# First version of a fused layernorm, causal self-attention and LoRA feed-forward kernel, hand-synchronised over five engines with a loop over the sequences

A Trainium2 kernel in raw Bass, reviewed for correctness before it was run.

## The reference

~~~python
import numpy as np
import jax
import jax.numpy as jnp
def _softmax(x, axis=-1):
    return jax.nn.softmax(x, axis=axis)
def _gelu(x):
    return jax.nn.gelu(x, approximate=True)
def _silu(x):
    return jax.nn.silu(x)
def _sigmoid(x):
    return jax.nn.sigmoid(x)
def _layernorm(x, axis=-1, eps=1e-05):
    m = jnp.mean(x, axis=axis, keepdims=True)
    v = jnp.var(x, axis=axis, keepdims=True)
    return (x - m) / jnp.sqrt(v + eps)
def _scatter_add(tgt, idx, src, axis=0):
    return tgt.at[idx].add(src)
def _segment_sum(src, seg, n):
    return jax.ops.segment_sum(src, seg, n)
kernel_name = 'mk_prb_d1_jaxref_r4_e9b5a7'
def setup_inputs(seed: int=0):
    np.random.seed(seed)
    _w = jnp.asarray
    def _L0_attn_setup():
        import jax, jax.numpy as jnp
        import numpy as np
        D_MODEL = 256
        N_HEAD = 16
        SEQ = 512
        BATCH = 2
        key = jax.random.key(seed)
        x = jax.random.normal(key, (BATCH, SEQ, D_MODEL), dtype=jnp.float32)
        return {'x': x}
    _L0_attn_in = _L0_attn_setup()
    def _L0_ffn_setup():
        import jax, jax.numpy as jnp
        import numpy as np
        LORA_DIM = 16
        LORA_TOKEN_INDEX = 1
        B, S, D, H = (4, 512, 256, 1024)
        key = jax.random.key(seed)
        ks = jax.random.split(key, 6)
        x = jax.random.normal(ks[0], (B, S, D), dtype=jnp.float32)
        W1 = jax.random.normal(ks[1], (H, D), dtype=jnp.float32) * 0.02
        b1 = jnp.zeros((H,), dtype=jnp.float32)
        W2 = jax.random.normal(ks[2], (D, H), dtype=jnp.float32) * 0.02
        b2 = jnp.zeros((D,), dtype=jnp.float32)
        scale = jnp.asarray(0.001, dtype=jnp.float32)
        return {'x': x, 'W1': W1, 'b1': b1, 'W2': W2, 'b2': b2, 'scale': scale}
    _L0_ffn_in = _L0_ffn_setup()
    _d = {'L0_attn_x': _L0_attn_in['x'], 'L0_ffn_W1': _L0_ffn_in['W1'], 'L0_ffn_b1': _L0_ffn_in['b1'], 'L0_ffn_W2': _L0_ffn_in['W2'], 'L0_ffn_b2': _L0_ffn_in['b2'], 'L0_ffn_scale': _L0_ffn_in['scale']}
    _x0 = _d['L0_attn_x']
    _d['L0_attn_x'] = jax.random.normal(jax.random.fold_in(jax.random.key(seed), 1), (8, 1024, 256), dtype=_x0.dtype)
    del _x0
    return _d
def reference(L0_attn_x, L0_ffn_W1, L0_ffn_b1, L0_ffn_W2, L0_ffn_b2, L0_ffn_scale):
    def _L0_attn_ref(x):
        import jax, jax.numpy as jnp
        import numpy as np
        D_MODEL = 256
        N_HEAD = 16
        SEQ = 512
        BATCH = 2
        B, S, D = x.shape
        H = N_HEAD
        hd = D // H
        qkv = x.reshape(B, S, H, hd).transpose(0, 2, 1, 3)
        q = k = v = qkv
        w = jnp.einsum('bhqd,bhkd->bhqk', q, k) / jnp.sqrt(jnp.asarray(hd, x.dtype))
        causal = jnp.tril(jnp.ones((S, S), dtype=bool))
        mask_value = jnp.finfo(w.dtype).min
        w = jnp.where(causal[None, None, :, :], w, mask_value)
        w = jax.nn.softmax(w, axis=-1)
        out = jnp.einsum('bhqk,bhkd->bhqd', w, v)
        return out.transpose(0, 2, 1, 3).reshape(B, S, D)
    def _L0_ffn_ref(x, W1, b1, W2, b2, scale):
        import jax, jax.numpy as jnp
        import numpy as np
        LORA_DIM = 16
        LORA_TOKEN_INDEX = 1
        B, S, D, H = (4, 512, 256, 1024)
        Bx, Sx, Dx = x.shape
        Hx = W1.shape[0]
        lt = jax.lax.dynamic_slice_in_dim(x, LORA_TOKEN_INDEX, LORA_DIM, axis=1)
        even = lt[:, ::2, :]
        odd = lt[:, 1::2, :]
        m1 = (even[:, :4, :, None] * odd[:, :4, None, :]).reshape(Bx, Hx, Dx)
        m2 = (even[:, 4:, :, None] * odd[:, 4:, None, :]).reshape(Bx, Dx, Hx)
        h = jnp.einsum('bsd,hd->bsh', x, W1) + scale * jnp.einsum('bsd,bhd->bsh', x, m1) + b1
        h = jax.nn.gelu(h, approximate=False)
        out = jnp.einsum('bsh,oh->bso', h, W2) + scale * jnp.einsum('bsh,boh->bso', h, m2) + b2
        return out
    x = L0_attn_x
    xn = _layernorm(x, axis=-1)
    x = x + _L0_attn_ref(xn) + _L0_ffn_ref(xn, L0_ffn_W1, L0_ffn_b1, L0_ffn_W2, L0_ffn_b2, L0_ffn_scale)
    return x
_drawn_inputs = setup_inputs
def setup_inputs(seed=0):
    import zlib
    import numpy as np
    out = dict(_drawn_inputs(seed))
    spreads = {'L0_ffn_b1': (0.0, 0.313), 'L0_ffn_b2': (0.0, 0.1)}
    factors = {}
    for name, (base, spread) in spreads.items():
        noise = np.random.default_rng([zlib.crc32(name.encode()), seed]).standard_normal(out[name].shape)
        drawn = base * np.exp(spread * noise) if base else spread * noise
        out[name] = jnp.asarray(drawn.astype(out[name].dtype))
    for name, factor in factors.items():
        out[name] = (out[name] * factor).astype(out[name].dtype)
    return out
~~~

## The kernel

A first version; none has passed the check yet.

The kernel computes x + attention(xn) + ffn(xn) for eight sequences, with attention and feed-forward work interleaved on the tensor engine. Scores come from scaled fp16 hi/lo pairs stacked along the contraction. The softmax denominator comes from a ones column beside V. The LoRA outer products are folded into W1 and W2 before the feed-forward matmuls, which run as three float32r passes. The next sequence's layernorm, transposes and loads are prepared during the current one, with counted semaphores ordering every hand-over and a `chain` semaphore ordering dependent vector instructions.

~~~python
from contextlib import ExitStack
import concourse.bass as bass
from concourse import mybir
FP32 = mybir.dt.float32
FP32R = mybir.dt.float32r
FP16 = mybir.dt.float16
I32 = mybir.dt.int32
ALU = mybir.AluOpType
ACT = mybir.ActivationFunctionType
B, S, D, HID = 8, 1024, 256, 1024
P = 128
HEADS, HD = 16, 16
NT = S // P
DT = D // P
MT = HID // P
BANK = 512
GH = 4
GROUPS = HEADS // GH
VW = 32
QSCALE = 1024.0
EXP_SCALE = HD ** -0.5 / QSCALE ** 2
EPS = 1e-5
CHUNK = 512
NLORA = 4
SLOTS = [
    [(0, 0, 512)],
    [(1, 128, 384), (3, 384, 128)],
    [(0, 512, 512)],
    [(2, 256, 256), (6, 768, 256)],
    [(1, 512, 512)],
    [(4, 512, 512)],
    [(2, 512, 512)],
    [(5, 640, 384), (7, 896, 128)],
    [(3, 512, 512)],
]
NS = len(SLOTS)
HALF0_DONE = 4
SLOTS_SEQ = NS * GROUPS
LEAD = 2
RING = 3
assert all(sum(n for _, _, n in segs) == BANK for segs in SLOTS)
assert sum(n for segs in SLOTS for _, _, n in segs) == sum(S - P * kb for kb in range(NT))
def columns(slot):
    at = 0
    for kb, q0, n in SLOTS[slot]:
        yield kb, q0, n, at, q0 == kb * P
        at += n
DIAG = [any(c[4] for c in columns(i)) for i in range(NS)]
DIAG_BEFORE = [sum(DIAG[:i]) for i in range(NS + 1)]
DIAG_GROUP = DIAG_BEFORE[NS]
def masks_until(slot):
    return slot // NS * DIAG_GROUP + DIAG_BEFORE[slot % NS]
TILES_0, TILES = 2 * LEAD, 2 * SLOTS_SEQ
MASKS_0, MASKS = masks_until(LEAD), DIAG_GROUP * GROUPS
FFN_CHUNKS = S // CHUNK
XT_USES = 4
TB = CHUNK // P
USES_0 = XT_USES
USES = FFN_CHUNKS * (MT + TB) + 2 * GROUPS + XT_USES
GELUS = FFN_CHUNKS * MT
STACK_DMAS = 3 * GH
PAIR_DMAS = 2 * DT
CONST_DMAS = 3
CHAIN = 45
CHAIN_0 = 16
def attention_ffn(nc, x, w1t, w2t, b1, b2, scale, out):
    ctx = ExitStack()
    with ctx:
        def sb(name, shape, dt=FP32):
            return ctx.enter_context(nc.sbuf_tensor(name, shape, dt))
        def pb(name, shape):
            return ctx.enter_context(nc.psum_tensor(name, shape, FP32))
        def sem(name):
            return ctx.enter_context(nc.semaphore(name))
        pair_dram = nc.dram_tensor("pair_dram", [B, HEADS, 2, HD, S], FP16, kind="Internal").ap()
        even_dram = nc.dram_tensor("even_dram", [B, 2 * NLORA, D], FP32, kind="Internal").ap()
        q_stack = sb("q_stack", [P, 2, 2, S], FP16)
        k_stack = sb("k_stack", [P, 2, GH, S], FP16)
        probs = sb("probs", [P, RING, GH, BANK])
        v_ones = sb("v_ones", [P, NT, HEADS, VW])
        xn = sb("xn", [P, NT, D])
        xt_w2 = sb("xt_w2", [P, DT * S])
        xt = xt_w2[:, :].rearrange("p (t s) -> p t s", t=DT)
        w2 = xt_w2[:, :].rearrange("p (t o) -> p t o", t=MT)
        w1 = sb("w1", [P, DT, HID])
        xt_hi = sb("xt_hi", [P, DT, S], FP32R)
        xt_lo = sb("xt_lo", [P, DT, S], FP32R)
        xt_pair = sb("xt_pair", [P, 2, DT, S], FP16)
        w1_hi = sb("w1_hi", [P, DT, HID], FP32R)
        w1_lo = sb("w1_lo", [P, DT, HID], FP32R)
        w2_hi = sb("w2_hi", [P, MT, D], FP32R)
        w2_lo = sb("w2_lo", [P, MT, D], FP32R)
        gelu = sb("gelu", [P, 2, CHUNK])
        g_hi = sb("g_hi", [P, MT, CHUNK], FP32R)
        g_lo = sb("g_lo", [P, MT, CHUNK], FP32R)
        even = sb("even", [P, 2 * NLORA, D])
        odd = sb("odd", [P, DT, 2 * NLORA])
        acc = sb("acc", [P, NT, D])
        o_sb = sb("o_sb", [P, 2, BANK])
        rden = sb("rden", [P, TB, GH, 1])
        o_norm = sb("o_norm", [P, TB, GH * HD])
        stats = sb("stats", [P, NT, 6])
        mean_var = sb("mean_var", [P, NT, 2])
        var_eps = sb("var_eps", [P, NT, 1])
        rstd = sb("rstd", [P, NT, 1])
        newton = sb("newton", [P, NT, 1])
        ident = sb("ident", [P, P])
        b1_sb = sb("b1_sb", [P, MT])
        b2_sb = sb("b2_sb", [P, D])
        scale_sb = sb("scale_sb", [P, 1])
        scores = pb("scores", [P, 2, 2 * BANK])
        o_ps = pb("o_ps", [P, 2, BANK])
        work = pb("work", [P, 2, BANK])
        consts_in = sem("consts_in")
        b1_in = sem("b1_in")
        ident_zero, ident_made = sem("ident_zero"), sem("ident_made")
        stack_zeroed, v_ones_made = sem("stack_zeroed"), sem("v_ones_made")
        x_in, acc_in, w1_in, w2_in = sem("x_in"), sem("acc_in"), sem("w1_in"), sem("w2_in")
        stacks_in = [sem("stacks_in0"), sem("stacks_in1")]
        even_out, even_in, pair_out, out_stored = sem("even_out"), sem("even_in"), sem("pair_out"), sem("out_stored")
        scores_ready, exp_done, masked, pv_done = sem("scores_ready"), sem("exp_done"), sem("masked"), sem("pv_done")
        o_evac = [sem("o_evac0"), sem("o_evac1")]
        work_ready = sem("work_ready")
        work_free = [sem("work_free0"), sem("work_free1")]
        g_split = sem("g_split")
        w1_ready, w2_ready = sem("w1_ready"), sem("w2_ready")
        xn_ready, pair_ready, xt_split, v_ready = sem("xn_ready"), sem("pair_ready"), sem("xt_split"), sem("v_ready")
        acc_done = sem("acc_done")
        chain = sem("chain")
        block = ctx.enter_context(nc.Block())
        def over_sequences(eng, sequence):
            with eng.Fori(0, B - 1) as b:
                sequence(b, False)
            sequence(B - 1, True)
        def worked_out(eng, value):
            return value if isinstance(value, int) else eng.to_reg(value)
        @block.sync
        def _(sp):
            def load_x(b):
                sp.dma_start(xn[:, :, :], x[b, :, :].rearrange("(t p) d -> p t d", p=P)).then_inc(x_in, 16)
            def load_acc(b):
                sp.dma_start(acc[:, :, :], x[b, :, :].rearrange("(t p) d -> p t d", p=P)).then_inc(acc_in, 16)
            def exchange_even(b):
                sp.dma_start(even_dram[b, :, :], xn[1:1 + 4 * NLORA:2, 0, :]).then_inc(even_out, 16)
                sp.wait_ge(even_out, 16 * b + 16)
                sp.dma_start(even[:, :, :], even_dram[b, :, :].partition_broadcast(P)).then_inc(even_in, 16)
            def store_pair(b):
                for half in range(2):
                    for t in range(DT):
                        sp.dma_start(pair_dram[b, HEADS // DT * t:HEADS // DT * (t + 1), half, :, :],
                                     xt_pair[:, half, t, :]).then_inc(pair_out, 16)
            def load_stacks(b, g):
                for j in range(GH):
                    rows = slice(64 * (j % 2), 64 * (j % 2) + 4 * HD)
                    head = pair_dram[b, GH * g + j, :, :, :]
                    sp.dma_start(q_stack[rows, g % 2, j // 2, :],
                                 head.rearrange("a c s -> (a c) s").unsqueeze(0).broadcast_to([2, 2 * HD, S]))\
                      .then_inc(stacks_in[g % 2], 16)
                    for half in range(2):
                        rows = slice(64 * (j % 2) + 2 * HD * half, 64 * (j % 2) + 2 * HD * (half + 1))
                        sp.dma_start(k_stack[rows, g % 2, j, :],
                                     head[half, :, :].unsqueeze(0).broadcast_to([2, HD, S]))\
                          .then_inc(stacks_in[g % 2], 16)
            load_x(0)
            load_acc(0)
            sp.dma_start(scale_sb[:, :], scale.partition_broadcast(P)).then_inc(consts_in, 16)
            sp.dma_start(b2_sb[:, :], b2.partition_broadcast(P)).then_inc(consts_in, 16)
            sp.dma_start(b1_sb[:, :], b1).then_inc(b1_in, 16)
            sp.wait_ge(xn_ready, 1)
            exchange_even(0)
            sp.wait_ge(pair_ready, 1)
            store_pair(0)
            sp.wait_ge(pair_out, 16 * PAIR_DMAS)
            sp.wait_ge(stack_zeroed, 1)
            load_stacks(0, 0)
            def sequence(b, last):
                sp.wait_ge(xt_split, b + 1)
                sp.dma_start(w1[:, :, :], w1t.rearrange("(t p) h -> p t h", p=P)).then_inc(w1_in, 16)
                sp.dma_start(w2, w2t.rearrange("(t p) o -> p t o", p=P)).then_inc(w2_in, 16)
                sp.wait_ge(scores_ready, TILES * b + 1)
                load_stacks(b, 1)
                if not last:
                    sp.wait_ge(v_ready, GROUPS * b + GROUPS)
                    load_x(b + 1)
                sp.wait_ge(scores_ready, TILES * b + 2 * NS)
                load_stacks(b, 2)
                if not last:
                    used, normed = worked_out(sp, b + 1), worked_out(sp, b + 2)
                    sp.wait_ge(w2_ready, used)
                    sp.wait_ge(xn_ready, normed)
                    exchange_even(b + 1)
                sp.wait_ge(scores_ready, TILES * b + 4 * NS)
                load_stacks(b, 3)
                if not last:
                    sp.wait_ge(pair_ready, b + 2)
                    stored, scored = worked_out(sp, 16 * PAIR_DMAS * b + 32 * PAIR_DMAS), worked_out(sp, TILES * b + 6 * NS)
                    store_pair(b + 1)
                    sp.wait_ge(pair_out, stored)
                    sp.wait_ge(scores_ready, scored)
                    load_stacks(b + 1, 0)
                sp.wait_ge(acc_done, b + 1)
                sp.dma_start(out[b, :, :].rearrange("(t p) d -> p t d", p=P), acc[:, :, :]).then_inc(out_stored, 16)
                if not last:
                    sp.wait_ge(out_stored, 16 * b + 16)
                    load_acc(b + 1)
            over_sequences(sp, sequence)
            sp.wait_ge(out_stored, 16 * B)
        @block.gpsimd
        def _(pool):
            pool.memset(k_stack[:, :, :, :].rearrange("p a h s -> p (a h s)").bitcast(FP32), 0.0).then_inc(stack_zeroed, 1)
            pool.memset(ident[:, :], 0.0).then_inc(ident_zero, 1)
            pool.memset(v_ones[:, :, :, HD:HD + 1], 1.0)
            pool.memset(v_ones[:, :, :, HD + 1:VW], 0.0).then_inc(v_ones_made, 1)
            pool.wait_ge(ident_zero, 1)
            pool.affine_select(out=ident[:, :], in_=ident[:, :], compare_op=ALU.not_equal, fill=1.0, base=0,
                               pattern=[[-1, P]], channel_multiplier=1).then_inc(ident_made, 1)
            def mask(b, slot):
                i = slot % NS
                if not DIAG[i]:
                    return
                exps = worked_out(pool, TILES * b + 2 * slot + 2)
                pool.wait_ge(ident_made, 1)
                pool.wait_ge(exp_done, exps)
                for _, _, _, at, diagonal in columns(i):
                    if diagonal:
                        blk = probs[:, slot % RING, :, at:at + P]
                        last = pool.affine_select(out=blk, in_=blk, compare_op=ALU.is_ge, fill=0.0, base=0,
                                                  pattern=[[0, GH], [1, P]], channel_multiplier=-1)
                last.then_inc(masked, 1)
            for slot in range(LEAD):
                mask(0, slot)
            def sequence(b, last):
                for slot in range(LEAD, SLOTS_SEQ if last else SLOTS_SEQ + LEAD):
                    mask(b, slot)
            over_sequences(pool, sequence)
        @block.scalar
        def _(act):
            def exps(b, slot):
                for half in range(2):
                    act.wait_ge(scores_ready, TILES * b + 2 * slot + half + 1)
                    act.activation(probs[:, slot % RING, 2 * half:2 * half + 2, :].rearrange("p h q -> p (h q)"),
                                   scores[:, half, :], ACT.Exp, scale=EXP_SCALE).then_inc(exp_done, 1)
            def gelus(b, c):
                for m in range(MT):
                    use = use_of(b, "ffn1", c, m)
                    act.wait_ge(work_ready, USES_0 + USES * b + use + 1)
                    if m >= 2:
                        act.wait_ge(g_split, GELUS * b + MT * c + m - 1)
                    act.activation(gelu[:, m % 2, :], work[:, use % 2, :], ACT.Gelu,
                                   bias=b1_sb[:, m:m + 1]).then_inc(work_free[use % 2], 1)
            for slot in range(LEAD):
                exps(0, slot)
            act.wait_ge(b1_in, 16)
            def sequence(b, last):
                for slot in range(SLOTS_SEQ):
                    if not last or slot + LEAD < SLOTS_SEQ:
                        exps(b, slot + LEAD)
                    if slot in FFN1_AFTER:
                        gelus(b, FFN1_AFTER.index(slot))
            over_sequences(act, sequence)
        @block.tensor
        def _(pe):
            def bank_for(b, use):
                pe.wait_ge(work_free[use % 2], (USES_0 + USES * b) // 2 + use // 2 if isinstance(b, int)
                           else b * (USES // 2) + USES_0 // 2 + use // 2)
                return use % 2
            def score_tile(b, slot, half):
                g, i = slot // NS % GROUPS, slot % NS
                if i == 0 and half == 0:
                    loads = 16 * STACK_DMAS * (slot // NS // 2 + 1)
                    pe.wait_ge(stacks_in[g % 2], 2 * 16 * STACK_DMAS * b + loads)
                for j in (2 * half, 2 * half + 1):
                    for kb, q0, n, at, _ in columns(i):
                        last = pe.matmul(scores[:, half, (j % 2) * BANK + at:(j % 2) * BANK + at + n],
                                         k_stack[:, g % 2, j, kb * P:(kb + 1) * P],
                                         q_stack[:, g % 2, j // 2, q0:q0 + n], start=at == 0, stop=True,
                                         skip_group_check=True)
                last.then_inc(scores_ready, 1)
            def times_v(b, slot):
                g, i = slot // NS, slot % NS
                if i == 0:
                    pe.wait_ge(v_ready, GROUPS * b + g + 1)
                pe.wait_ge(exp_done, TILES * b + 2 * slot + 2)
                if DIAG[i]:
                    pe.wait_ge(masked, MASKS * b + masks_until(slot + 1))
                for kb, q0, n, at, _ in columns(i):
                    half = q0 // BANK
                    if kb == 0 and g:
                        pe.wait_ge(o_evac[half], GROUPS * b + g)
                    for j in range(GH):
                        last = pe.matmul(o_ps[VW * j:VW * (j + 1), half, q0 % BANK:q0 % BANK + n],
                                         v_ones[:, kb, GH * g + j, :], probs[:, slot % RING, j, at:at + n],
                                         start=kb == 0, stop=True, skip_group_check=True)
                last.then_inc(pv_done, 1)
            def ffn1(b, c):
                tok = slice(CHUNK * c, CHUNK * (c + 1))
                if c == 0:
                    pe.wait_ge(w1_ready, b + 1)
                    pe.wait_ge(xt_split, b + 1)
                for m in range(MT):
                    hid = slice(P * m, P * (m + 1))
                    bank = bank_for(b, use_of(b, "ffn1", c, m))
                    passes = [(w, xx, t) for t in range(DT) for w, xx in ((w1_hi, xt_hi), (w1_hi, xt_lo), (w1_lo, xt_hi))]
                    for n, (w, xx, t) in enumerate(passes):
                        last = pe.matmul(work[:, bank, :], w[:, t, hid], xx[:, t, tok],
                                         start=n == 0, stop=n == len(passes) - 1)
                    last.then_inc(work_ready, 1)
            def ffn2(b, c, tb):
                if tb == 0:
                    pe.wait_ge(w2_ready, b + 1)
                    pe.wait_ge(g_split, GELUS * b + MT * (c + 1))
                tok = slice(P * tb, P * (tb + 1))
                bank = bank_for(b, use_of(b, "ffn2", c, tb))
                passes = [(gg, w, m) for m in range(MT) for gg, w in ((g_hi, w2_hi), (g_hi, w2_lo), (g_lo, w2_hi))]
                for n, (gg, w, m) in enumerate(passes):
                    last = pe.matmul(work[:, bank, 0:D], gg[:, m, tok], w[:, m, :],
                                     start=n == 0, stop=n == len(passes) - 1)
                last.then_inc(work_ready, 1)
            def transpose_o(b, g, half):
                pe.wait_ge(o_evac[half], GROUPS * b + g + 1)
                bank = bank_for(b, use_of(b, "o", g, half))
                for t in range(TB):
                    last = pe.transpose(work[:, bank, P * t:P * (t + 1)], o_sb[:, half, P * t:P * (t + 1)], ident[:, :])
                last.then_inc(work_ready, 1)
            def transpose_xn(b, u):
                if isinstance(b, int) and b < 0:
                    bank = u % 2
                    if u >= 2:
                        pe.wait_ge(work_free[bank], u // 2)
                    pe.wait_ge(xn_ready, 1)
                else:
                    bank = bank_for(b, use_of(b, "xn", u))
                    pe.wait_ge(xn_ready, b + 2)
                for t in range(BANK // P):
                    last = pe.transpose(work[:, bank, P * t:P * (t + 1)],
                                        xn[:, 4 * (u % 2) + t, P * (u // 2):P * (u // 2 + 1)], ident[:, :])
                last.then_inc(work_ready, 1)
            pe.wait_ge(ident_made, 1)
            for u in range(XT_USES):
                transpose_xn(-1, u)
            for slot in range(LEAD):
                for half in range(2):
                    if slot:
                        pe.wait_ge(exp_done, 2 * slot + half - 1)
                    score_tile(0, slot, half)
            def sequence(b, last):
                for slot in range(SLOTS_SEQ):
                    ahead = slot + LEAD if not last or slot + LEAD < SLOTS_SEQ else None
                    for half in range(2):
                        if ahead is not None:
                            pe.wait_ge(exp_done, TILES * b + 2 * ahead + half - 1)
                            score_tile(b, ahead, half)
                        if half == 0:
                            times_v(b, slot)
                    for what, *arg in EXTRAS[slot]:
                        if what == "ffn1":
                            ffn1(b, *arg)
                        elif what == "ffn2":
                            ffn2(b, *arg)
                        elif what == "o":
                            transpose_o(b, *arg)
                        elif not last:
                            transpose_xn(b, *arg)
            over_sequences(pe, sequence)
        @block.vector
        def _(dve):
            steps = [0]
            def link(base, ins):
                steps[0] += 1
                ins.then_inc(chain, 1)
                dve.wait_ge(chain, base + steps[0])
            def layernorm(base, b):
                dve.wait_ge(x_in, 16 * b + 16)
                for t in range(NT):
                    ins = dve.bn_stats(stats[:, t, :], xn[:, t, :])
                steps[0] += 1
                ins.then_inc(chain, 1)
                count = worked_out(dve, base + steps[0])
                dve.wait_ge(v_ones_made, 1)
                dve.wait_ge(chain, count)
                for t in range(NT):
                    ins = dve.bn_aggr(mean_var[:, t, :], stats[:, t, :])
                link(base, ins)
                link(base, dve.tensor_scalar(var_eps[:, :, :], mean_var[:, :, 1:2], EPS, None, ALU.add))
                link(base, dve.tensor_scalar(newton[:, :, :].bitcast(I32), var_eps[:, :, :].bitcast(I32), 1, None,
                                             ALU.logical_shift_right))
                link(base, dve.tensor_scalar(rstd[:, :, :].bitcast(I32), newton[:, :, :].bitcast(I32), -1.0,
                                             float(0x5F3759DF), ALU.mult, ALU.add))
                for _ in range(3):
                    link(base, dve.scalar_tensor_tensor(newton[:, :, :], rstd[:, :, :], -0.5, rstd[:, :, :], ALU.mult, ALU.mult))
                    link(base, dve.tensor_tensor(newton[:, :, :], newton[:, :, :], var_eps[:, :, :], ALU.mult))
                    link(base, dve.scalar_tensor_tensor(rstd[:, :, :], newton[:, :, :], 1.5, rstd[:, :, :], ALU.add, ALU.mult))
                for t in range(NT):
                    ins = dve.tensor_scalar(xn[:, t, :], xn[:, t, :], mean_var[:, t, 0:1], rstd[:, t, :],
                                            ALU.subtract, ALU.mult)
                ins.then_inc(xn_ready, 1)
            def evac_xt(ready, u, bank):
                dve.wait_ge(work_ready, ready)
                dve.tensor_copy(xt[:, u // 2, BANK * (u % 2):BANK * (u % 2 + 1)], work[:, bank, :])\
                   .then_inc(work_free[bank], 1)
            def split_pair(base, b, free):
                dve.wait_ge(work_free[1], free)
                dve.wait_ge(work_free[0], free)
                if not (isinstance(b, int) and b == 0):
                    dve.wait_ge(pair_out, 16 * PAIR_DMAS * b)
                link(base, dve.tensor_scalar(xt_pair[:, 0, :, :], xt, QSCALE, None, ALU.mult))
                dve.scalar_tensor_tensor(xt_pair[:, 1, :, :], xt, QSCALE, xt_pair[:, 0, :, :], ALU.mult, ALU.subtract)\
                   .then_inc(pair_ready, 1)
            def split(base, hi, lo, full, done):
                link(base, dve.tensor_copy(hi, full))
                dve.tensor_tensor(lo, full, hi.bitcast(FP32), ALU.subtract).then_inc(done, 1)
            def split_xt(base):
                rows = xt[:, :, 2:2 + 4 * NLORA:2]
                dve.tensor_scalar(odd[:, :, :], rows, scale_sb[:, 0:1], None, ALU.mult)
                split(base, xt_hi[:, :, :], xt_lo[:, :, :], xt, xt_split)
            def copy_v(g):
                dve.tensor_copy(v_ones[:, :, GH * g:GH * (g + 1), 0:HD],
                                xn[:, :, GH * HD * g:GH * HD * (g + 1)].rearrange("p t (h d) -> p t h d", h=GH))\
                   .then_inc(v_ready, 1)
            def weights(base, b):
                dve.wait_ge(w1_in, 16 * b + 16)
                dve.wait_ge(even_in, 16 * b + 16)
                for t in range(DT):
                    for i in range(NLORA):
                        part = w1[:, t, D * i:D * (i + 1)]
                        ins = dve.scalar_tensor_tensor(part, even[:, i, :], odd[:, t, i:i + 1], part, ALU.mult, ALU.add)
                link(base, ins)
                split(base, w1_hi[:, :, :], w1_lo[:, :, :], w1[:, :, :], w1_ready)
                dve.wait_ge(w2_in, 16 * b + 16)
                step = HID // D
                cols = D // NLORA
                w2_v = w2.rearrange("p (c t) o -> p c t o", t=DT)
                for t in range(DT):
                    for i in range(NLORA):
                        part = w2_v[:, :, t, cols * i:cols * (i + 1)]
                        ins = dve.scalar_tensor_tensor(
                            part, even[:, NLORA + i, :].rearrange("p (a c) -> p c a", c=step),
                            odd[:, t, NLORA + i:NLORA + i + 1], part, ALU.mult, ALU.add)
                link(base, ins)
                split(base, w2_hi[:, :, :], w2_lo[:, :, :], w2, w2_ready)
            def evac_o(b, g, half):
                slots = NS * g + (HALF0_DONE if half == 0 else NS)
                dve.wait_ge(pv_done, SLOTS_SEQ * b + slots)
                dve.tensor_copy(o_sb[:, half, :], o_ps[:, half, :]).then_inc(o_evac[half], 1)
            def add_o(base, b, g, half):
                use = use_of(b, "o", g, half)
                dve.wait_ge(work_ready, USES_0 + USES * b + use + 1)
                o_t = work[:, use % 2, :].rearrange("p (t h c) -> p t h c", t=TB, h=GH)
                link(base, dve.reciprocal(rden[:, :, :, :], o_t[:, :, :, HD:HD + 1]))
                norm = o_norm[:, :, :].rearrange("p t (h c) -> p t h c", h=GH)
                ins = dve.tensor_tensor(norm, o_t[:, :, :, 0:HD], rden[:, :, :, :].broadcast_to([P, TB, GH, HD]), ALU.mult)
                ins.then_inc(work_free[use % 2], 1)
                dve.wait_ge(work_free[use % 2], freed(b, use))
                part = acc[:, TB * half:TB * (half + 1), GH * HD * g:GH * HD * (g + 1)]
                return dve.tensor_tensor(part, part, o_norm[:, :, :], ALU.add)
            def freed(b, use):
                return b * (USES // 2) + (USES_0 // 2 + use // 2 + 1)
            def split_gelu(base, b, c):
                for m in range(MT):
                    use = use_of(b, "ffn1", c, m)
                    dve.wait_ge(work_free[use % 2], freed(b, use))
                    split(base, g_hi[:, m, :], g_lo[:, m, :], gelu[:, m % 2, :], g_split)
            def add_ffn(b, c, tb):
                use = use_of(b, "ffn2", c, tb)
                dve.wait_ge(work_ready, USES_0 + USES * b + use + 1)
                part = acc[:, TB * c + tb, :]
                dve.tensor_tensor(part, part, work[:, use % 2, 0:D], ALU.add).then_inc(work_free[use % 2], 1)
            layernorm(0, 0)
            for u in range(XT_USES):
                evac_xt(u + 1, u, u % 2)
            split_pair(0, 0, XT_USES // 2)
            dve.wait_ge(xn_ready, 1)
            for g in range(GROUPS):
                copy_v(g)
            dve.wait_ge(consts_in, 32)
            split_xt(0)
            assert steps[0] == CHAIN_0, steps[0]
            def sequence(b, last):
                steps[0] = 0
                base = CHAIN_0 + CHAIN * b
                dve.wait_ge(xt_split, b + 1)
                weights(base, b)
                dve.wait_ge(acc_in, 16 * b + 16)
                link(base, dve.tensor_tensor(acc[:, :, :], acc[:, :, :], b2_sb[:, :].unsqueeze(1).broadcast_to([P, NT, D]), ALU.add))
                for g in range(GROUPS):
                    c = g // 2
                    if g % 2:
                        for tb in range(2):
                            add_ffn(b, c, tb)
                    if g:
                        add_o(base, b, g - 1, 1)
                    if g % 2:
                        for tb in range(2, TB if g == 1 else TB - 1):
                            add_ffn(b, c, tb)
                    if g == 2 and not last:
                        for u in range(XT_USES):
                            use = use_of(b, "xn", u)
                            if u == 2:
                                evac_o(b, g, 0)
                            evac_xt(USES_0 + USES * b + use + 1, u, use % 2)
                        split_pair(base, b + 1, freed(b, use_of(b, "xn", XT_USES - 1)))
                    else:
                        evac_o(b, g, 0)
                    if g == 1 and not last:
                        layernorm(base, b + 1)
                    if g == 3 and not last:
                        split_xt(base)
                        dve.wait_ge(xn_ready, b + 2)
                        for gg in range(GROUPS - 1):
                            copy_v(gg)
                    add_o(base, b, g, 0)
                    evac_o(b, g, 1)
                    if g % 2 == 0:
                        split_gelu(base, b, c)
                if not last:
                    copy_v(GROUPS - 1)
                add_ffn(b, FFN_CHUNKS - 1, TB - 1)
                add_o(base, b, GROUPS - 1, 1).then_inc(acc_done, 1)
                assert last or steps[0] == CHAIN, steps[0]
            over_sequences(dve, sequence)
FFN1_AFTER = [NS - 1, 3 * NS - 1]
EXTRAS = [[] for _ in range(SLOTS_SEQ)]
for _g in range(GROUPS):
    EXTRAS[NS * _g + 6].append(("o", _g, 0))
    if _g:
        EXTRAS[NS * _g + 2].append(("o", _g - 1, 1))
for _c, _s in enumerate(FFN1_AFTER):
    EXTRAS[_s].append(("ffn1", _c))
    for _t in range(TB):
        EXTRAS[min(_s + 1 + _t, _s + NS) if _c == 0 or _t < TB - 1 else SLOTS_SEQ - 1].append(("ffn2", _c, _t))
for _u, _i in enumerate((2, 3, 4, 5)):
    EXTRAS[2 * NS + _i].append(("xn", _u))
EXTRAS[SLOTS_SEQ - 1].append(("o", GROUPS - 1, 1))
def _uses():
    order = []
    for extras in EXTRAS:
        for what, *arg in extras:
            order += [("ffn1", *arg, m) for m in range(MT)] if what == "ffn1" else [(what, *arg)]
    return order
USE = {last: {key: n for n, key in enumerate(k for k in _uses() if not (last and k[0] == "xn"))} for last in (False, True)}
assert len(USE[False]) == USES and USES % 2 == 0 and USES_0 % 2 == 0
def use_of(b, *key):
    return USE[isinstance(b, int) and b == B - 1][key]
def kernel(**inputs):
    import numpy as np
    import concourse.bacc as bacc
    from concourse.bass_utils import run_bass_kernel_spmd
    nc = bacc.Bacc("TRN2", target_bir_lowering=False, num_devices=1)
    arrays = {
        "x": np.ascontiguousarray(inputs["L0_attn_x"]),
        "w1t": np.ascontiguousarray(np.transpose(inputs["L0_ffn_W1"])),
        "w2t": np.ascontiguousarray(np.transpose(inputs["L0_ffn_W2"])),
        "b1": np.ascontiguousarray(np.transpose(np.reshape(inputs["L0_ffn_b1"], (MT, P)))),
        "b2": np.reshape(inputs["L0_ffn_b2"], (D,)),
        "scale": np.reshape(inputs["L0_ffn_scale"], (1,)),
    }
    args = [nc.dram_tensor(n, a.shape, mybir.dt.from_np(a.dtype), kind="ExternalInput").ap() for n, a in arrays.items()]
    args.append(nc.dram_tensor("out", (B, S, D), FP32, kind="ExternalOutput").ap())
    attention_ffn(nc, *args)
    r = run_bass_kernel_spmd(nc, [arrays], core_ids=[0])
    return r.results[0]["out"]
~~~

## The check

The check is the build for the chip, then a run in the instruction-level simulator with its race detector on. The run must end, and the outputs must be finite and agree with the reference within bounds. The ways it can end:

A. it passes
B. a data race: two accesses to the same memory (SBUF, PSUM or DRAM) that nothing orders, a PSUM bank conflict among them
C. a semaphore race: a wait that different increments can meet, or an increment or clear that is not ordered with a wait and can change what the wait sees
D. deadlock or hang: instructions wait on each other for ever, whether the build finds the cycle, the simulator stops, or the run times out
E. NaN or inf turns up in an output or on the way
F. wrong values: finite, but they differ from the reference by more than the check allows
G. a read of memory that was never written or still holds another tile's data, or an access out of bounds
H. the build refuses the kernel: no space, an operand or instruction that the hardware rules do not allow, or a check of the builder such as low-precision accumulation
I. the chip stops the program with an error

## The review, before the run

**Space.** SBUF adds up to about 203 KiB per partition, under about 208 KiB usable. PSUM is 4 + 2 + 2 banks, exactly eight.

**Scores and probs.** Tile (s, half) waits for `exp_done` at `2 * ahead + half - 1`, which is the exp of slot s-1 on the same banks. `probs` has three slots and 36 % 3 = 0. The exp of slot s follows the scores of s, which PE issues after `times_v(s-3)`, and that waited for `masked`. Safe.

**PSUM flags.** In `scores`, only the segment at column 0 starts, so the second segment finds clear bits and overwrites. In `o_ps`, kb 0 covers the whole bank in each head's quadrant before any accumulation. Half 0 ends after slot 3, matching `HALF0_DONE = 4`.

**o_ps reuse.** Group 0 of the next sequence has no `o_evac` wait. However, `transpose_o(b, 3, half)` already waited for both halves in slots 33 and 35. Safe.

**Work banks.** There are 36 uses per sequence and 4 at the start. The final sequence drops four, so parity holds. `freed` gives 18b + 3 + use//2, which agrees with `bank_for`. ACT and DVE both increment `work_free`, but PE's wait serialises the uses of each bank.

**Stacks, pair and even.** Each parity gets 192 counts per load and two loads per sequence. Waits at 1, 18, 36 and 54 tiles protect the slot being reloaded. `xt_pair` waits for `pair_out`, and `even` waits for `w2_ready`.

**xt/w2 alias.** The w2 load waits for `xt_split`, which is after the last read of xt. The next `evac_xt` comes after `weights`.

**Chain count.** The start has 14 + 1 + 1 = 16 links. A sequence has 5 + 9 + 16 + 11 + 3 + 1 = 45. Both asserts hold.

**Deadlock.** The order on SP, PE, ACT and DVE was followed through slots 6, 8, 11, 20–24, 26, 29, 33 and 35. Every wait is met by work already issued. `load_stacks(b + 1, 0)` precedes the `acc_done` wait.

**Layouts and numerics.** The m1 and m2 reshapes match the views of w1 and w2. Tokens 1,3,…,15 and 2,4,…,16 are the right rows. Exponents stay near 15 without a max subtraction, and the fp16 hi part stays near 5,000.

**Vector dependencies on the same engine.** Nearly every one is closed by `link` or a wait on the engine's own semaphore. `o_norm` has `dve.wait_ge(work_free[use % 2], freed(b, use))`, the xt evacuations have the two `work_free` waits in `split_pair`, and `copy_v` waits for `xn_ready`. The Trainium skill's VectorE page says that consecutive vector instructions are not safe for read-after-write without a semaphore.

`acc` is the exception. The last instruction of `add_o` is `tensor_tensor(part, part, o_norm[:, :, :], ALU.add)`, and it increments nothing except on the final call.

- At g = 1, `add_o(base, b, 0, 1)` writes acc tiles 4–7. `add_ffn(b, 0, 2)` and `add_ffn(b, 0, 3)` use tiles 2 and 3, so they are disjoint.
- At g = 3, `add_o(base, b, 2, 1)` writes `acc[:, 4:8, 128:192]`. The very next vector instruction is `add_ffn(b, 1, 2)`, which reads and writes `acc[:, 6, :]`. Columns 128–191 of tile 6 overlap.

The only wait between them is `work_ready` for use 32. PE started use 32 after `work_free[0]` for use 30, which is `add_ffn(b, 1, 1)`. It never waited for use 31's release, and the acc add comes after that release anyway. No path of semaphores leads from the acc write to the read.

The deferred `add_ffn(b, 1, 3)` is safe, because the link in `add_o(b, 3, 0)` stands between. Every other `add_ffn` has a link after the last overlapping write.

This g = 3 pair deserves the least trust. It occurs in the first sequence, so the race detector should meet it there if it checks one engine's own pipeline.

**Remaining doubt.** Several DMAs pair differently shaped views of equal size, such as [8,16,1024] with [128,1024]. The builder might refuse them. The fp32 matmuls at output partitions 32, 64 and 96 also rely on the tile position being inferred.

Chances: A 17%, B 61%, C 3%, D 3%, E 1%, F 3%, G 2%, H 9%, I 1%.

Forecast: B

## The result

The version failed with a data race.

~~~text
RaceCondition: Single-core race (core 0)
READ(acc) without proper synchronization with prior op WRITE(acc) which is DVE instruction #174, but this READ is only synchronized with DVE instructions through #173.
Prior Instruction I-3745 : DVE TensorTensor wait:S[work_free1]>=R[DVE_tmp_3742] out=[dt.float32@acc_set+1152:[[2048, 128], [256, 4], [1, 64]]] in=[dt.float32@acc_set+1152:[[2048, 128], [256, 4], [1, 64]], dt.float32@o_norm_set:[[256, 128], [1, 256]]] op=AluOpType.add 
Current Instruction I-3749 : DVE TensorTensor wait:S[work_ready]>=R[DVE_tmp_3746] out=[dt.float32@acc_set+1536:[[2048, 128], [1, 256]]] in=[dt.float32@acc_set+1536:[[2048, 128], [1, 256]], dt.float32@work_set:[[1024, 128], [1, 256]]] op=AluOpType.add  update:S[work_free0]++1
~~~

## The repair

A later version passed the same check. Against the failing version:

~~~diff
--- before.py
+++ after.py
@@ -61,7 +61,7 @@
 STACK_DMAS = 3 * GH
 PAIR_DMAS = 2 * DT
 CONST_DMAS = 3
-CHAIN = 45
+CHAIN = 52
 CHAIN_0 = 16
 def attention_ffn(nc, x, w1t, w2t, b1, b2, scale, out):
     ctx = ExitStack()
@@ -465,6 +465,7 @@
                 dve.wait_ge(work_ready, USES_0 + USES * b + use + 1)
                 part = acc[:, TB * c + tb, :]
                 dve.tensor_tensor(part, part, work[:, use % 2, 0:D], ALU.add).then_inc(work_free[use % 2], 1)
+                dve.wait_ge(work_free[use % 2], freed(b, use))
             layernorm(0, 0)
             for u in range(XT_USES):
                 evac_xt(u + 1, u, u % 2)
@@ -488,7 +489,7 @@
                         for tb in range(2):
                             add_ffn(b, c, tb)
                     if g:
-                        add_o(base, b, g - 1, 1)
+                        link(base, add_o(base, b, g - 1, 1))
                     if g % 2:
                         for tb in range(2, TB if g == 1 else TB - 1):
                             add_ffn(b, c, tb)
@@ -508,7 +509,7 @@
                         dve.wait_ge(xn_ready, b + 2)
                         for gg in range(GROUPS - 1):
                             copy_v(gg)
-                    add_o(base, b, g, 0)
+                    link(base, add_o(base, b, g, 0))
                     evac_o(b, g, 1)
                     if g % 2 == 0:
                         split_gelu(base, b, c)
~~~

## Which parts matter

Each of these was run through the same check:

- the repair without its part at lines 468 to 468 (from `layernorm(0, 0)`) of the failing version: passed the check
- only the part of the repair at lines 64 to 64 (from `CHAIN = 45`) of the failing version: was refused by the build ("AssertionError: 45 /   line 365, in attention_ffn: @block.vector /   line 520, in _: over_sequences(dve, sequence)")
- only the part of the repair at lines 491 to 491 (from `add_o(base, b, g - 1, 1)`) of the failing version: was refused by the build ("AssertionError: 48 /   line 365, in attention_ffn: @block.vector /   line 520, in _: over_sequences(dve, sequence)")
- only the part of the repair at lines 511 to 511 (from `add_o(base, b, g, 0)`) of the failing version: was refused by the build ("AssertionError: 49 /   line 365, in attention_ffn: @block.vector /   line 520, in _: over_sequences(dve, sequence)")
- the repair without its part at lines 64 to 64 (from `CHAIN = 45`) of the failing version: was refused by the build ("AssertionError: 52 /   line 365, in attention_ffn: @block.vector /   line 521, in _: over_sequences(dve, sequence)")
- the repair without its part at lines 491 to 491 (from `add_o(base, b, g - 1, 1)`) of the failing version: was refused by the build ("AssertionError: 49 /   line 365, in attention_ffn: @block.vector /   line 521, in _: over_sequences(dve, sequence)")

## Why

**The fault.** The last statement of `add_o`, `return dve.tensor_tensor(part, part, o_norm[:, :, :], ALU.add)`, writes `acc` and increments no semaphore. Only the final call adds `.then_inc(acc_done, 1)`. At g = 3, `add_o(base, b, g - 1, 1)` is followed directly by `add_ffn(b, c, tb)` with c = 1 and tb = 2, which reads part of what was just written.

**The tool's addresses.** A row of `acc` is 8 × 256 = 2048 elements.
- The write starts at 1152 = 4·256 + 128, as four runs of 64 at step 256. These are tiles 4–7, columns 128–191, so g = 2 and half = 1.
- The read starts at 1536 = 6·256 and covers 256 elements, which is tile 6.
- The two overlap in columns 128–191 of tile 6.

**The count.** Counting vector compute instructions from one:
- The part before the loop has 49: layernorm 36, evacuations 4, pair 2, V copies 4, `split_xt` 3.
- `weights` and the b2 add bring the total to 70.
- g = 0 ends at 91, g = 1 at 139 and g = 2 at 169.
- In g = 3, two `add_ffn` are 170 and 171. `add_o` is then 172 (reciprocal), 173 (multiply) and 174 (add to `acc`).

This matches "#174" in the first sequence. Number 173 increments `work_free[1]`, and the vector engine waits for it, hence "only synchronized with DVE instructions through #173". Nothing covers 174.

The one wait before the read is `work_ready` for use 32. PE began that use after bank 0 was released by use 30, which is number 171. That path carries no news of 174.

**Why only here.** At g = 1 the same order occurs, but `add_ffn(b, 0, 2)` and `add_ffn(b, 0, 3)` use tiles 2 and 3 while `add_o` wrote tiles 4–7. In the other places where the vector engine reads again what it wrote to `acc`, a `link` lies between the overlapping accesses.

**The repair.** `link(base, add_o(base, b, g - 1, 1))` makes the add increment `chain`, and the vector engine waits for that count before the next `add_ffn`. This is a real completion wait placed between the write and the read, so it cures the race and does not merely silence the check.

`CHAIN = 52` is bookkeeping the new links require. The g > 0 call adds three links per sequence and the half-0 call adds four, so 45 + 3 + 4 = 52. The refusals with 45, 48, 49 and 52 are all the assert on `steps[0]`, and they say nothing about the race.

The added `dve.wait_ge(work_free[use % 2], freed(b, use))` in `add_ffn` is not needed: the repair without it passed. It stands after an `add_ffn`, not between `add_o` and the `add_ffn` that follows.

**What stays open.** No run drops `link(base, add_o(base, b, g, 0))` with a matching `CHAIN`. By the code it is unrelated to this failure: that call writes tiles 0–3, and a link precedes every later read of them. Of the two new links, this reading needs the g > 0 one alone, with `CHAIN = 48` (not run). The g > 0 link was also never removed from the repair by itself with a matching `CHAIN`, so its necessity rests on the tool's two addresses and the code.

## On a chip

The Trainium skill's VectorE page reports that a vector instruction reading what the one before it just wrote, with no semaphore between, can see the tail of that write stale on trn2, so the missing order is a real hazard there. Whether this pair would go wrong is not shown: the overlap is the third of four 64-column runs, not the tail, the read reaches it only after 128 other columns, and a wait on `work_ready` stands between.

## The review in hindsight

The forecast was right, and so was the place. The deciding step was to set aside the vector instructions that end in `link` or wait on their own semaphore, ask which remained, and find that `add_o`'s last add "increments nothing except on the final call".

The review then compared tile and column ranges for each following `add_ffn`. That separated the harmless g = 1 pair, tiles 2–3 against 4–7, from the g = 3 pair: `acc[:, 4:8, 128:192]` against `acc[:, 6, :]`. Those are the tool's offsets 1152 and 1536.

It also closed the one indirect route, by noting that use 32 needs only use 30's release of bank 0. Its remark that the pair occurs in the first sequence agrees with counting to instruction 174. Its claim that every other `add_ffn` has a link after the last overlapping write fits the passing run without the extra wait in `add_ffn`. That run kept both new links, however, so it does not test the claim alone.

## What to carry to other kernels

In a hand-synchronised kernel, list every vector instruction whose result is read or overwritten, or whose input is overwritten, by a later vector instruction, and name the increment and wait, or the explicit drain, between the two; program order on the vector engine does not count. Compare address ranges for each trip: the same two calls were disjoint at g = 1 and overlapped at g = 3. A semaphore released by the instruction just before the write does not cover the write. When links are added, update the per-trip count that later waits are built on, as `CHAIN` had to be here.
